# A change to a kernel

A Trainium2 kernel in Tile. Each change is traced through the code before it is run; then its result is given, and at the end why.

## The inputs

From the reference program:

~~~python
kernel_name = 'mk_flamingo_gated_d2_seqx_r8_79eb75'
~~~

The reference program's inputs, by name, type and shape:

~~~text
x: float32 [16, 128, 256]
ctx_2048: float32 [16, 128, 256]
g_xattn: float32 [2]
g_ffn: float32 [2]
L0_xattn_ssm_kernel: float32 [16, 256]
L0_xattn_D: float32 [16]
L0_ffn_w12: float32 [8, 256, 256]
L0_ffn_w3: float32 [8, 256, 128]
L0_ffn_router_w: float32 [8, 256]
L0_ffn_expert_bias: float32 [8]
L0_ffn_sw1: float32 [1024, 256]
L0_ffn_sw2: float32 [1024, 256]
L0_ffn_sw3: float32 [256, 1024]
L1_ffn_Wr: float32 [32, 256]
L1_ffn_br: float32 [32]
L1_ffn_W1: float32 [32, 128, 256]
L1_ffn_W2: float32 [32, 256, 128]
L1_ffn_Ws1: float32 [256, 256]
L1_ffn_Ws2: float32 [256, 256]
~~~

## The kernel

This version passes the check below.

~~~python
from contextlib import ExitStack
import numpy as np
import concourse.bass as bass
import concourse.tile as tile
from concourse import mybir
from concourse._compat import with_exitstack
from concourse.masks import make_causal_mask, make_identity
F32 = mybir.dt.float32
I32 = mybir.dt.int32
U32 = mybir.dt.uint32
AF = mybir.ActivationFunctionType
ALU = mybir.AluOpType
AX = mybir.AxisListType
P = 128
B = 16
D = 256
KC = D // P
EPS = 1e-5
NEG = -3.0e38
CH = 4
NCHUNK = B // CH
TOK = CH * P
SSM_H, SSM_I = 16, 8
HALF = B // 2
E0, SH0 = 8, 8
E1, SH1, TOPK1, G1 = 32, 2, 6, 8
NE1 = E1 + SH1
SPLIT1 = 16
NH, HD = 16, 16
@with_exitstack
def flamingo(ctx: ExitStack, tc: tile.TileContext, a: dict, out: bass.AP):
    nc = tc.nc
    V, S, G, T = nc.vector, nc.scalar, nc.gpsimd, nc.tensor
    base = ctx.enter_context(tc.tile_pool(name="base", bufs=1))
    wpool = ctx.enter_context(tc.tile_pool(name="weights", bufs=1))
    small = ctx.enter_context(tc.tile_pool(name="small", bufs=3))
    psum = ctx.enter_context(tc.tile_pool(name="psum", bufs=2, space=bass.MemoryType.PSUM))
    def bank(tag, name, bufs):
        return psum.tile([P, 512], F32, tag=tag, name=name, bufs=bufs)
    xs = [base.tile([P, D], F32, tag=f"x{b}", name=f"x{b}") for b in range(B)]
    cs = [base.tile([P, D], F32, tag=f"c{b}", name=f"c{b}") for b in range(B)]
    cT = [base.tile([P, KC, HALF, P], F32, tag=f"cT{i}", name=f"cT{i}") for i in range(2)]
    def row(name, n):
        t = base.tile([P, n], F32, tag=name, name=name)
        nc.scalar.dma_start(out=t, in_=bass.AP(tensor=a[name].tensor, offset=0, ap=[[0, P], [1, n]]))
        return t
    tg_x, tg_f = row("g_xattn", 2), row("g_ffn", 2)
    d_row = row("L0_xattn_D", SSM_H)
    bias0 = row("L0_ffn_expert_bias", E0)
    br1 = row("L1_ffn_br", E1)
    rw0 = base.tile([P, KC, E0], F32, tag="rw0", name="rw0")
    nc.scalar.dma_start(out=rw0, in_=a["rw0"])
    rw1 = base.tile([P, KC, E1], F32, tag="rw1", name="rw1")
    nc.scalar.dma_start(out=rw1, in_=a["rw1"])
    def load_half(i):
        for b in range(i * HALF, (i + 1) * HALF):
            nc.sync.dma_start(out=xs[b], in_=a["x"][b])
        for kc in range(KC):
            nc.sync.dma_start(out=cT[i][:, kc], in_=a["ctxT"][kc, :, i * HALF : (i + 1) * HALF, :])
    ident = base.tile([P, P], F32, tag="ident", name="ident")
    make_identity(nc, ident)
    causal = base.tile([P, P], F32, tag="causal", name="causal")
    make_causal_mask(nc, causal, mask_val=NEG)
    io_i = base.tile([P, E1], I32, tag="io_i", name="io_i")
    G.iota(io_i, pattern=[[1, E1]], base=0, channel_multiplier=0)
    io_f = base.tile([P, E1], F32, tag="io_f", name="io_f")
    V.tensor_copy(io_f, io_i)
    pick = base.tile([P, 2], F32, tag="pick", name="pick")
    V.tensor_reduce(pick, ident.rearrange("p (r m d) -> p m r d", m=2, d=HD), AX.XY, ALU.add)
    S.activation(tg_x, tg_x, AF.Tanh)
    S.activation(tg_f, tg_f, AF.Tanh)
    def norm_T(pool, tiles, dst, label):
        n = len(tiles)
        st = small.tile([P, n, 6], F32, tag="st", name=f"st_{label}")
        mv = small.tile([P, n, 2], F32, tag="mv", name=f"mv_{label}")
        rs = small.tile([P, n], F32, tag="rs", name=f"rs_{label}")
        for i, b in enumerate(tiles):
            V.bn_stats(out=st[:, i, :], in_=xs[b])
            V.bn_aggr(out=mv[:, i, :], in_=st[:, i, :])
        V.tensor_scalar_add(rs, mv[:, :, 1], EPS)
        S.activation(rs, rs, AF.Sqrt)
        V.reciprocal(rs, rs)
        for i in range(0, n, 2):
            tp = bank("tr", f"tp_{label}_{i}", 2)
            for k in range(2):
                xn = pool.tile([P, D], F32, tag="xn", name=f"xn_{label}_{i + k}", bufs=3)
                V.tensor_scalar(
                    xn, xs[tiles[i + k]], mv[:, i + k, 0:1], rs[:, i + k : i + k + 1], ALU.subtract, ALU.mult
                )
                for kc in range(KC):
                    at = (k * KC + kc) * P
                    T.transpose(tp[:, at : at + P], xn[:, kc * P : (kc + 1) * P], ident)
            S.copy(dst(i // 2), tp.rearrange("p (k c t) -> p k c t", k=2, c=KC))
    with tc.tile_pool(name="conv", bufs=2) as cv:
        toe = [cv.tile([P, 4, D], F32, tag=f"toe{i}", name=f"toe{i}", bufs=1) for i in range(SSM_H // 4)]
        load_half(0)
        han = []
        for i in range(SSM_H // 2):
            u = cv.tile([P, 2, D], F32, tag="han", name=f"han{i}")
            nc.sync.dma_start(
                out=u,
                in_=bass.AP(tensor=a["ssm_rev"].tensor, offset=i * 2 * (P + D), ap=[[1, P], [P + D, 2], [1, D]]),
            )
            han.append(u)
        load_half(1)
        wB = wpool.tile([P, KC, 2, SH0 * P], F32, tag="wB", name="sw12")
        nc.sync.dma_start(out=wB[:, :, 0], in_=a["sw1"])
        nc.sync.dma_start(out=wB[:, :, 1], in_=a["sw2"])
        wC = wpool.tile([P, SH0 + E0, D], F32, tag="wC", name="sw3w3")
        nc.sync.dma_start(out=wC[:, :SH0], in_=a["sw3"])
        nc.sync.dma_start(out=wC[:, SH0:], in_=a["w3"])
        wA = wpool.tile([P, KC, E0, D], F32, tag="wA", name="w12")
        nc.sync.dma_start(out=wA, in_=a["w12"])
        for b in range(B):
            nc.sync.dma_start(out=cs[b], in_=a["ctx"][b])
        eye2 = cv.tile([P, D], F32, tag="eye2", name="eye2", bufs=1)
        V.memset(eye2, 0.0)
        V.tensor_copy(eye2[:, :P], ident)
        for h in range(SSM_H):
            V.scalar_tensor_tensor(
                toe[h // 4][:, h % 4, :], eye2, d_row[:, h : h + 1], han[h // 2][:, h % 2, ::-1], ALU.mult, ALU.add
            )
        def prepare(i):
            qT = cv.tile([P, KC, HALF, P], F32, tag="qT", name=f"qT{i}")
            norm_T(
                cv,
                list(range(i * HALF, (i + 1) * HALF)),
                lambda j: qT[:, :, 2 * j : 2 * j + 2, :].rearrange("p c k t -> p k c t"),
                f"conv{i}",
            )
            return qT
        def convolve(i, qT):
            oT = cv.tile([P, KC, HALF, P], F32, tag="oT", name=f"oT{i}")
            n = HALF * SSM_I
            for h in range(SSM_H):
                hs = slice(h * SSM_I, (h + 1) * SSM_I)
                kv = cv.tile([P, KC, HALF, SSM_I, SSM_I], F32, tag="kv", name=f"kv{i}_{h}", bufs=2)
                full = [P, HALF, SSM_I, SSM_I]
                for kc in range(KC):
                    c = cT[i][:, kc, :, hs]
                    G.tensor_tensor(
                        kv[:, kc], c.unsqueeze(3).to_broadcast(full), c.unsqueeze(2).to_broadcast(full), ALU.mult
                    )
                t = toe[h // 4][:, h % 4]
                for lb in range(KC):
                    y = bank("mm", f"y{i}_{h}_{lb}", 4)
                    for kc in range(lb + 1):
                        off = (lb - kc) * P
                        T.matmul(
                            y,
                            lhsT=t[:, off : off + P],
                            rhs=kv[:, kc].rearrange("p b i j -> p (b i j)"),
                            start=(kc == 0),
                            stop=(kc == lb),
                        )
                    pr = cv.tile([P, n, SSM_I], F32, tag="pr", name=f"pr{i}_{h}_{lb}", bufs=3)
                    V.tensor_tensor(
                        pr.rearrange("p (b j) i -> p b j i", b=HALF),
                        y.rearrange("p (b i j) -> p b j i", b=HALF, i=SSM_I),
                        qT[:, lb, :, hs].unsqueeze(2).to_broadcast(full),
                        ALU.mult,
                    )
                    V.tensor_reduce(
                        oT[:, lb, :, hs], pr.rearrange("p (b j) i -> p b j i", b=HALF), AX.X, ALU.add
                    )
            for j in range(HALF):
                b = i * HALF + j
                tp = bank("tr", f"to{b}", 2)
                for lb in range(KC):
                    T.transpose(tp[:, lb * P : (lb + 1) * P], oT[:, lb, j, :], ident)
                V.scalar_tensor_tensor(xs[b], tp[:, :D], tg_x[:, 0:1], xs[b], ALU.mult, ALU.add)
        qTs = [prepare(i) for i in range(2)]
        for i in range(2):
            convolve(i, qTs[i])
    work = ctx.enter_context(tc.tile_pool(name="work", bufs=2))
    def chunk_T(c, label):
        xT = work.tile([P, KC, TOK], F32, tag="xT", name=f"xT_{label}{c}")
        norm_T(
            work,
            list(range(c * CH, (c + 1) * CH)),
            lambda j: xT[:, :, 2 * j * P : 2 * (j + 1) * P].rearrange("p c (k t) -> p k c t", k=2),
            f"{label}{c}",
        )
        return xT
    def router(xT, rw, ne, label):
        lg = bank("tr", f"lg_{label}", 2)
        for t in range(CH):
            for kc in range(KC):
                T.matmul(
                    lg[:, t * ne : (t + 1) * ne],
                    lhsT=xT[:, kc, t * P : (t + 1) * P],
                    rhs=rw[:, kc, :],
                    start=(kc == 0),
                    stop=(kc == KC - 1),
                )
        return lg[:, : CH * ne].rearrange("p (t e) -> p t e", t=CH)
    def top_mask(score, n, k, label):
        m8 = small.tile([P, CH, 8], F32, tag="m8", name=f"m8_{label}")
        i8 = small.tile([P, CH, 8], U32, tag="i8", name=f"i8_{label}")
        for t in range(CH):
            V.max(m8[:, t, :], score[:, t, :])
            V.max_index(i8[:, t, :], m8[:, t, :], score[:, t, :])
        f8 = small.tile([P, CH, 8], F32, tag="f8", name=f"f8_{label}")
        V.tensor_copy(f8, i8)
        eq = small.tile([P, CH, k, n], F32, tag=f"eq{n}_{k}", name=f"eq_{label}", bufs=1)
        mask = small.tile([P, CH, n], F32, tag=f"mask{n}", name=f"mask_{label}")
        V.tensor_tensor(
            eq,
            io_f[:, :n].unsqueeze(1).unsqueeze(1).to_broadcast([P, CH, k, n]),
            f8[:, :, :k].unsqueeze(3).to_broadcast([P, CH, k, n]),
            ALU.is_equal,
        )
        V.tensor_reduce(mask, eq.rearrange("p t k n -> p t n k"), AX.X, ALU.add)
        return mask
    def normalised(s, mask, ne, tiny, scale, tg, label):
        w = small.tile([P, CH, ne], F32, tag=f"w{ne}", name=f"w_{label}")
        V.tensor_tensor(w, s, mask, ALU.mult)
        den = small.tile([P, CH], F32, tag="den", name=f"den_{label}")
        V.tensor_reduce(den, w, AX.X, ALU.add)
        V.tensor_scalar_add(den, den, tiny)
        V.reciprocal(den, den)
        V.tensor_scalar(den, den, scale, tg, ALU.mult, ALU.mult)
        gate = small.tile([P, CH, ne], F32, tag=f"gate{ne}", name=f"gate_{label}", bufs=2)
        V.tensor_tensor(gate, w, den.unsqueeze(2).to_broadcast([P, CH, ne]), ALU.mult)
        return gate
    def route0(xT, c):
        lg = router(xT, rw0, E0, f"r0_{c}")
        s = small.tile([P, CH, E0], F32, tag="s0", name=f"s0_{c}")
        S.activation(s, lg, AF.Sigmoid)
        sel = small.tile([P, CH, E0], F32, tag="sel0", name=f"sel0_{c}")
        V.tensor_tensor(sel, s, bias0.unsqueeze(1).to_broadcast([P, CH, E0]), ALU.add)
        mask = top_mask(sel, E0, 2, f"e0_{c}")
        return normalised(s, mask, E0, 1e-9, 1.0, tg_f[:, 0:1], f"r0_{c}")
    def route1(xT, c):
        lg = router(xT, rw1, E1, f"r1_{c}")
        s = small.tile([P, CH, E1], F32, tag="s1", name=f"s1_{c}")
        V.tensor_tensor(s, lg, br1.unsqueeze(1).to_broadcast([P, CH, E1]), ALU.add)
        S.activation(s, s, AF.Sigmoid)
        v = s.rearrange("p t (g q) -> p (t g) q", q=4)
        hi = small.tile([P, CH * G1, 2], F32, tag="hi", name=f"hi_{c}")
        lo = small.tile([P, CH * G1, 2], F32, tag="lo", name=f"lo_{c}")
        V.tensor_tensor(hi, v[:, :, 0:2], v[:, :, 2:4], ALU.max)
        V.tensor_tensor(lo, v[:, :, 0:2], v[:, :, 2:4], ALU.min)
        m1 = small.tile([P, CH * G1], F32, tag="m1", name=f"m1_{c}")
        m2 = small.tile([P, CH * G1], F32, tag="m2", name=f"m2_{c}")
        m3 = small.tile([P, CH * G1], F32, tag="m3", name=f"m3_{c}")
        V.tensor_tensor(m1, hi[:, :, 0], hi[:, :, 1], ALU.max)
        V.tensor_tensor(m2, hi[:, :, 0], hi[:, :, 1], ALU.min)
        V.tensor_tensor(m3, lo[:, :, 0], lo[:, :, 1], ALU.max)
        V.tensor_tensor(m2, m2, m3, ALU.max)
        gw = small.tile([P, CH, G1], F32, tag="gw", name=f"gw_{c}")
        V.tensor_tensor(gw.rearrange("p t g -> p (t g)"), m1, m2, ALU.add)
        gmask = top_mask(gw, G1, 4, f"g1_{c}")
        ms = small.tile([P, CH, E1], F32, tag="ms", name=f"ms_{c}")
        V.tensor_tensor(
            ms.rearrange("p t (g q) -> p (t g) q", q=4),
            v,
            gmask.rearrange("p t g -> p (t g)").unsqueeze(2).to_broadcast([P, CH * G1, 4]),
            ALU.mult,
        )
        mask = top_mask(ms, E1, TOPK1, f"e1_{c}")
        return normalised(s, mask, E1, 1e-20, 2.5, tg_f[:, 1:2], f"r1_{c}")
    def up(w, xT, name):
        ps = bank("mm", name, 4)
        for kc in range(KC):
            T.matmul(ps, lhsT=w(kc), rhs=xT[:, kc, :], start=(kc == 0), stop=(kc == KC - 1))
        return ps
    def down(hids, ws, gate, c, label):
        for t0 in range(0, CH, 2):
            o = bank("o", f"o_{label}_{t0}", 2)
            for k in range(2):
                for j, (h, w) in enumerate(zip(hids, ws)):
                    T.matmul(
                        o[:, k * D : (k + 1) * D],
                        lhsT=h[:, (t0 + k) * P : (t0 + k + 1) * P],
                        rhs=w,
                        start=(j == 0),
                        stop=(j == len(hids) - 1),
                    )
            for k in range(2):
                xb = xs[c * CH + t0 + k]
                V.scalar_tensor_tensor(xb, o[:, k * D : (k + 1) * D], gate(t0 + k), xb, ALU.mult, ALU.add)
    def glu(w1, w2, xT, h, label):
        p1 = up(w1, xT, f"pg_{label}")
        p2 = up(w2, xT, f"pu_{label}")
        s = work.tile([P, TOK], F32, tag="act", name=f"silu_{label}", bufs=3)
        S.activation(s, p1, AF.Silu)
        V.tensor_tensor(h, s, p2, ALU.mult)
    def ffn0(c, xT, gate):
        shared = []
        for j in range(SH0):
            if j % 4 == 0:
                big = work.tile([P, 4, TOK], F32, tag="big", name=f"hs{c}_{j}", bufs=4)
            cols = slice(j * P, (j + 1) * P)
            shared.append(big[:, j % 4, :])
            glu(lambda kc: wB[:, kc, 0, cols], lambda kc: wB[:, kc, 1, cols], xT, shared[j], f"s{c}_{j}")
        pending = lambda: down(
            shared, [wC[:, j, :] for j in range(SH0)], lambda t: tg_f[:, 0:1], c, f"s{c}"
        )
        for e in range(E0):
            h = work.tile([P, TOK], F32, tag="h", name=f"he{c}_{e}", bufs=3)
            glu(lambda kc: wA[:, kc, e, :P], lambda kc: wA[:, kc, e, P:], xT, h, f"e{c}_{e}")
            pending()
            pending = lambda h=h, e=e: down(
                [h], [wC[:, SH0 + e, :]], lambda t: gate[:, t, e : e + 1], c, f"e{c}_{e}"
            )
        pending()
    xT = chunk_T(0, "f0")
    gate = route0(xT, 0)
    for c in range(NCHUNK):
        now = xT, gate
        if c + 1 < NCHUNK:
            xT = chunk_T(c + 1, "f0")
            gate = route0(xT, c + 1)
        ffn0(c, *now)
    n2 = NE1 - SPLIT1
    w1b = wpool.tile([P, KC, SPLIT1, P], F32, tag="wB", name="W1a")
    w2a = wpool.tile([P, SPLIT1, D], F32, tag="wD", name="W2a")
    w1a = wpool.tile([P, KC, n2, P], F32, tag="wA", name="W1b")
    w2b = wpool.tile([P, n2, D], F32, tag="wC", name="W2b")
    nc.sync.dma_start(out=w1b, in_=a["W1"][:, :, :SPLIT1, :])
    nc.sync.dma_start(out=w2a, in_=a["W2"][:, :SPLIT1, :])
    nc.sync.dma_start(out=w1a[:, :, : E1 - SPLIT1], in_=a["W1"][:, :, SPLIT1:, :])
    nc.sync.dma_start(out=w1a[:, :, E1 - SPLIT1 :], in_=a["Ws1"])
    nc.sync.dma_start(out=w2b[:, : E1 - SPLIT1], in_=a["W2"][:, SPLIT1:, :])
    nc.sync.dma_start(out=w2b[:, E1 - SPLIT1 :], in_=a["Ws2"])
    def scores(b, xT):
        kz = work.tile([P, KC, 2, P], F32, tag="kz", name=f"kz{b}")
        for m in range(2):
            V.tensor_scalar_mul(kz[:, :, m, :], cT[b // HALF][:, :, b % HALF, :], pick[:, m : m + 1])
        ex = work.tile([P, NH, P], F32, tag="big", name=f"ex{b}", bufs=4)
        cols = slice((b % CH) * P, (b % CH + 1) * P)
        for r in range(4):
            sc = bank("mm", f"sc{b}_{r}", 4)
            rows = slice(32 * r, 32 * (r + 1))
            for kc in range(KC):
                T.matmul(
                    sc[:, kc * D : (kc + 1) * D],
                    lhsT=xT[rows, kc, cols],
                    rhs=kz[rows, kc].rearrange("p m t -> p (m t)"),
                    start=True,
                    stop=True,
                )
            V.tensor_tensor(
                ex[:, 4 * r : 4 * r + 4, :],
                sc.rearrange("p (h t) -> p h t", t=P),
                causal.unsqueeze(1).to_broadcast([P, 4, P]),
                ALU.add,
            )
        mx = small.tile([P, NH], F32, tag="mx", name=f"mx{b}")
        V.tensor_reduce(mx, ex, AX.X, ALU.max)
        scale = HD**-0.5
        V.tensor_scalar_mul(mx, mx, -scale)
        den = small.tile([P, NH], F32, tag="aden", name=f"aden{b}")
        for i in range(NH):
            S.activation(
                ex[:, i, :], ex[:, i, :], AF.Exp, bias=mx[:, i : i + 1], scale=scale, accum_out=den[:, i : i + 1]
            )
        rd = small.tile([P, NH], F32, tag="rd", name=f"rd{b}")
        V.reciprocal(
            rd.rearrange("p (c r m) -> p r c m", c=KC, m=2), den.rearrange("p (r c m) -> p r c m", c=KC, m=2)
        )
        V.tensor_scalar_mul(rd, rd, tg_x[:, 1:2])
        return ex, rd
    def values(b, ex, rd):
        pT = work.tile([P, NH, P], F32, tag="big", name=f"pT{b}", bufs=4)
        for r in range(4):
            tp = bank("tr", f"pt{b}_{r}", 2)
            for i in range(4):
                T.transpose(tp[:, i * P : (i + 1) * P], ex[:, 4 * r + i, :], ident)
            dst = pT[:, 4 * r : 4 * r + 4, :].rearrange("p h t -> p (h t)")
            (S.copy if r % 2 else V.tensor_copy)(dst, tp)
        o = bank("o", f"av{b}", 2)
        for r in range(4):
            for kc in range(KC):
                for m in range(2):
                    h = 8 * kc + 2 * r + m
                    T.matmul(
                        o[:, h * HD : (h + 1) * HD],
                        lhsT=pT[:, 4 * r + 2 * kc + m, :],
                        rhs=cs[b][:, h * HD : (h + 1) * HD],
                        start=True,
                        stop=True,
                    )
        av = work.tile([P, NH, HD], F32, tag="av", name=f"avs{b}")
        V.tensor_tensor(
            av,
            o[:, :D].rearrange("p (h d) -> p h d", d=HD),
            rd.unsqueeze(2).to_broadcast([P, NH, HD]),
            ALU.mult,
        )
        G.tensor_tensor(xs[b], xs[b], av.rearrange("p h d -> p (h d)"), ALU.add)
    xT = chunk_T(0, "at")
    pending = None
    for b in range(B):
        if b % CH == 0:
            now = xT
            if b + CH < B:
                xT = chunk_T(b // CH + 1, "at")
        got = scores(b, now)
        if pending is not None:
            values(*pending)
        pending = (b, *got)
    values(*pending)
    def hidden1(e, xT, c):
        w = (lambda kc: w1b[:, kc, e, :]) if e < SPLIT1 else (lambda kc: w1a[:, kc, e - SPLIT1, :])
        ps = up(w, xT, f"p1_{c}_{e}")
        r = work.tile([P, TOK], F32, tag="act", name=f"relu_{c}_{e}", bufs=3)
        S.activation(r, ps, AF.Relu)
        h = work.tile([P, TOK], F32, tag="h", name=f"h1_{c}_{e}", bufs=3)
        S.activation(h, r, AF.Square)
        return h
    def ffn1(c, xT, gate):
        pending = None
        for e in range(NE1):
            h = hidden1(e, xT, c)
            if pending is not None:
                pending()
            w = w2a[:, e, :] if e < SPLIT1 else w2b[:, e - SPLIT1, :]
            g = (lambda t, e=e: gate[:, t, e : e + 1]) if e < E1 else (lambda t: tg_f[:, 1:2])
            pending = lambda h=h, w=w, g=g, e=e: down([h], [w], g, c, f"m{c}_{e}")
        pending()
        for b in range(c * CH, (c + 1) * CH):
            nc.sync.dma_start(out=out[b], in_=xs[b])
    xT = chunk_T(0, "f1")
    gate = route1(xT, 0)
    for c in range(NCHUNK):
        now = xT, gate
        if c + 1 < NCHUNK:
            xT = chunk_T(c + 1, "f1")
            gate = route1(xT, c + 1)
        ffn1(c, *now)
def _rows(w):
    w = np.moveaxis(w, -1, 0)
    return np.moveaxis(w.reshape(KC, P, *w.shape[1:]), 0, 1)
def _layout(i):
    blocks = lambda w: np.moveaxis(w.T.reshape(-1, P, w.shape[0]), 0, 1)
    pad = np.zeros((SSM_H, P), np.float32)
    return {
        "x": i["x"],
        "ctx": i["ctx_2048"],
        "ctxT": i["ctx_2048"].transpose(2, 0, 1).reshape(KC, P, B, P),
        "g_xattn": i["g_xattn"],
        "g_ffn": i["g_ffn"],
        "ssm_rev": np.concatenate([i["L0_xattn_ssm_kernel"][:, ::-1], pad], axis=1),
        "L0_xattn_D": i["L0_xattn_D"],
        "L0_ffn_expert_bias": i["L0_ffn_expert_bias"],
        "L1_ffn_br": i["L1_ffn_br"],
        "rw0": _rows(i["L0_ffn_router_w"]),
        "rw1": _rows(i["L1_ffn_Wr"]),
        "w12": _rows(i["L0_ffn_w12"]),
        "w3": i["L0_ffn_w3"].transpose(2, 0, 1),
        "sw1": _rows(i["L0_ffn_sw1"]),
        "sw2": _rows(i["L0_ffn_sw2"]),
        "sw3": blocks(i["L0_ffn_sw3"]),
        "W1": _rows(i["L1_ffn_W1"]),
        "W2": i["L1_ffn_W2"].transpose(2, 0, 1),
        "Ws1": _rows(i["L1_ffn_Ws1"].reshape(SH1, P, D)),
        "Ws2": blocks(i["L1_ffn_Ws2"]),
    }
def kernel(**inputs):
    import concourse.bacc as bacc
    from concourse.bass_utils import run_bass_kernel_spmd
    laid = _layout({k: np.asarray(v) for k, v in inputs.items()})
    nc = bacc.Bacc("TRN2", target_bir_lowering=False, num_devices=1)
    arrays, args = {}, {}
    for name, v in laid.items():
        v = np.ascontiguousarray(v)
        arrays[f"in_{name}"] = v
        args[name] = nc.dram_tensor(f"in_{name}", v.shape, mybir.dt.from_np(v.dtype), kind="ExternalInput").ap()
    out = nc.dram_tensor("out_0", (B, P, D), F32, kind="ExternalOutput").ap()
    with tile.TileContext(nc) as tc:
        flamingo(tc, args, out)
    r = run_bass_kernel_spmd(nc, [arrays], core_ids=[0])
    return r.results[0]["out_0"]
~~~

## The check

Each version is built for the chip and then run in the instruction-level simulator with its race detector on. The run must end, and the outputs must be finite and agree with the reference within bounds. A version can fail by a data race, a semaphore race, a deadlock, NaN or inf, wrong values, a read of memory that it has not written, or a refusal by the build. The simulator fills memory that was never written with NaN and refuses most reads of bytes that still belong to an earlier tile. Tile gives a tile its slot at its first write; tiles of one tag take their slots in the order in which the code first writes them, while other ready work may be reordered; a deadlock over slots is found when the kernel is built. The race detector takes semaphore waits and drains, with what follows from them, as order. Queue order serves between TensorE's matmuls and transposes, except in the row-tile case below; on another engine it does not order a compute instruction's write after an earlier compute instruction's read, whatever the distance. It also counts as data races, when nothing orders them, two engines on one PSUM bank and 32-partition quadrant, reads included; two matmuls from different row tiles of one tiling mode into one bank and quadrant; and two Pool instructions in which different Q7 cores both read or both write the same 16 partitions, the cores being counted from each operand's start partition. A wait on an engine's compute instruction covers its earlier compute instructions. Most reads of SBUF or PSUM bytes last written under another tensor's name are refused, padding included.

## Change 1, to the kernel above

~~~diff
--- before.py
+++ after.py
@@ -7,6 +7,7 @@
 from concourse.masks import make_causal_mask, make_identity
 F32 = mybir.dt.float32
 I32 = mybir.dt.int32
+BF16 = mybir.dt.bfloat16
 U32 = mybir.dt.uint32
 AF = mybir.ActivationFunctionType
 ALU = mybir.AluOpType
@@ -24,8 +25,12 @@
 HALF = B // 2
 E0, SH0 = 8, 8
 E1, SH1, TOPK1, G1 = 32, 2, 6, 8
-NE1 = E1 + SH1
-SPLIT1 = 16
+CAP1 = B * P
+NT1 = B * TOPK1 + E1 - 1
+ROW = D + 2
+W1_ROW = KC * P + D
+W1_END = (E1 + SH1) * W1_ROW
+NACC = 3
 NH, HD = 16, 16
 @with_exitstack
 def flamingo(ctx: ExitStack, tc: tile.TileContext, a: dict, out: bass.AP):
@@ -34,11 +39,11 @@
     base = ctx.enter_context(tc.tile_pool(name="base", bufs=1))
     wpool = ctx.enter_context(tc.tile_pool(name="weights", bufs=1))
     small = ctx.enter_context(tc.tile_pool(name="small", bufs=3))
+    dram = ctx.enter_context(tc.tile_pool(name="dram", bufs=1, space=bass.MemoryType.DRAM))
     psum = ctx.enter_context(tc.tile_pool(name="psum", bufs=2, space=bass.MemoryType.PSUM))
     def bank(tag, name, bufs):
         return psum.tile([P, 512], F32, tag=tag, name=name, bufs=bufs)
     xs = [base.tile([P, D], F32, tag=f"x{b}", name=f"x{b}") for b in range(B)]
-    cs = [base.tile([P, D], F32, tag=f"c{b}", name=f"c{b}") for b in range(B)]
     cT = [base.tile([P, KC, HALF, P], F32, tag=f"cT{i}", name=f"cT{i}") for i in range(2)]
     def row(name, n):
         t = base.tile([P, n], F32, tag=name, name=name)
@@ -67,9 +72,35 @@
     V.tensor_copy(io_f, io_i)
     pick = base.tile([P, 2], F32, tag="pick", name="pick")
     V.tensor_reduce(pick, ident.rearrange("p (r m d) -> p m r d", m=2, d=HD), AX.XY, ALU.add)
+    before_me = base.tile([P, P], BF16, tag="before_me", name="before_me")
+    V.memset(before_me, 1.0)
+    G.affine_select(
+        out=before_me, in_=before_me, pattern=[[1, P]], compare_op=ALU.is_gt, fill=0.0, base=0, channel_multiplier=-1
+    )
+    ones_b = base.tile([P, P], BF16, tag="ones_b", name="ones_b")
+    V.memset(ones_b, 1.0)
+    cum = [base.tile([P, E1], BF16, tag="cum0", name="cum_start")]
+    V.memset(cum[0], 0.0)
+    region = base.tile([P, E1], F32, tag="region", name="region")
+    V.tensor_scalar_mul(region, io_f, float(CAP1))
+    pi = base.tile([P, 1], I32, tag="pi", name="pi")
+    G.iota(pi, pattern=[[0, 1]], base=0, channel_multiplier=1)
+    pf = base.tile([P, 1], F32, tag="pf", name="pf")
+    V.tensor_copy(pf, pi)
+    aside = base.tile([P, 1], I32, tag="aside", name="aside")
+    G.iota(aside, pattern=[[0, 1]], base=B * P, channel_multiplier=1)
+    tokens = base.tile([P, B], I32, tag="tokens", name="tokens")
+    G.iota(tokens, pattern=[[P, B]], base=0, channel_multiplier=1)
+    sent = dram.tile([(E1 + 1) * CAP1, ROW], F32, tag="sent", name="sent")
+    acc = [dram.tile([(B + 1) * P, D], F32, tag=f"acc{i}", name=f"acc{i}") for i in range(NACC)]
+    zero = base.tile([P, D], F32, tag="zero", name="zero")
+    G.memset(zero, 0.0)
+    for i in range(NACC):
+        for b in range(B + 1):
+            nc.scalar.dma_start(out=acc[i][b * P : (b + 1) * P, :], in_=zero)
     S.activation(tg_x, tg_x, AF.Tanh)
     S.activation(tg_f, tg_f, AF.Tanh)
-    def norm_T(pool, tiles, dst, label):
+    def norm_T(pool, tiles, dst, label, keep=None):
         n = len(tiles)
         st = small.tile([P, n, 6], F32, tag="st", name=f"st_{label}")
         mv = small.tile([P, n, 2], F32, tag="mv", name=f"mv_{label}")
@@ -83,7 +114,15 @@
         for i in range(0, n, 2):
             tp = bank("tr", f"tp_{label}_{i}", 2)
             for k in range(2):
-                xn = pool.tile([P, D], F32, tag="xn", name=f"xn_{label}_{i + k}", bufs=3)
+                xn = pool.tile(
+                    [P, D],
+                    F32,
+                    tag="xn" if keep is None else "xnk",
+                    name=f"xn_{label}_{i + k}",
+                    bufs=3 if keep is None else CH,
+                )
+                if keep is not None:
+                    keep.append(xn)
                 V.tensor_scalar(
                     xn, xs[tiles[i + k]], mv[:, i + k, 0:1], rs[:, i + k : i + k + 1], ALU.subtract, ALU.mult
                 )
@@ -103,16 +142,17 @@
             )
             han.append(u)
         load_half(1)
-        wB = wpool.tile([P, KC, 2, SH0 * P], F32, tag="wB", name="sw12")
+        wts = wpool.tile([P, W1_END], F32, tag="w", name="wts0")
+        wB = wts[:, : KC * 2 * SH0 * P].rearrange("p (c k n) -> p c k n", c=KC, k=2)
         nc.sync.dma_start(out=wB[:, :, 0], in_=a["sw1"])
         nc.sync.dma_start(out=wB[:, :, 1], in_=a["sw2"])
-        wC = wpool.tile([P, SH0 + E0, D], F32, tag="wC", name="sw3w3")
+        at = KC * 2 * SH0 * P
+        wC = wts[:, at : at + (SH0 + E0) * D].rearrange("p (b n) -> p b n", n=D)
+        at += (SH0 + E0) * D
         nc.sync.dma_start(out=wC[:, :SH0], in_=a["sw3"])
         nc.sync.dma_start(out=wC[:, SH0:], in_=a["w3"])
-        wA = wpool.tile([P, KC, E0, D], F32, tag="wA", name="w12")
+        wA = wts[:, at : at + KC * E0 * D].rearrange("p (c e n) -> p c e n", c=KC, e=E0)
         nc.sync.dma_start(out=wA, in_=a["w12"])
-        for b in range(B):
-            nc.sync.dma_start(out=cs[b], in_=a["ctx"][b])
         eye2 = cv.tile([P, D], F32, tag="eye2", name="eye2", bufs=1)
         V.memset(eye2, 0.0)
         V.tensor_copy(eye2[:, :P], ident)
@@ -174,7 +214,7 @@
             convolve(i, qTs[i])
     work = ctx.enter_context(tc.tile_pool(name="work", bufs=2))
     def chunk_T(c, label):
-        xT = work.tile([P, KC, TOK], F32, tag="xT", name=f"xT_{label}{c}")
+        xT = work.tile([P, KC, TOK], F32, tag="xT", name=f"xT_{label}{c}", bufs=3)
         norm_T(
             work,
             list(range(c * CH, (c + 1) * CH)),
@@ -194,7 +234,7 @@
                     stop=(kc == KC - 1),
                 )
         return lg[:, : CH * ne].rearrange("p (t e) -> p t e", t=CH)
-    def top_mask(score, n, k, label):
+    def top_mask(score, n, k, label, full=False):
         m8 = small.tile([P, CH, 8], F32, tag="m8", name=f"m8_{label}")
         i8 = small.tile([P, CH, 8], U32, tag="i8", name=f"i8_{label}")
         for t in range(CH):
@@ -211,7 +251,7 @@
             ALU.is_equal,
         )
         V.tensor_reduce(mask, eq.rearrange("p t k n -> p t n k"), AX.X, ALU.add)
-        return mask
+        return (m8, eq, mask) if full else mask
     def normalised(s, mask, ne, tiny, scale, tg, label):
         w = small.tile([P, CH, ne], F32, tag=f"w{ne}", name=f"w_{label}")
         V.tensor_tensor(w, s, mask, ALU.mult)
@@ -258,8 +298,37 @@
             gmask.rearrange("p t g -> p (t g)").unsqueeze(2).to_broadcast([P, CH * G1, 4]),
             ALU.mult,
         )
-        mask = top_mask(ms, E1, TOPK1, f"e1_{c}")
-        return normalised(s, mask, E1, 1e-20, 2.5, tg_f[:, 1:2], f"r1_{c}")
+        m8, eq, mask = top_mask(ms, E1, TOPK1, f"e1_{c}", full=True)
+        den = small.tile([P, CH], F32, tag="den", name=f"den_r1_{c}")
+        V.tensor_reduce(den, m8[:, :, :TOPK1], AX.X, ALU.add)
+        V.tensor_scalar_add(den, den, 1e-20)
+        V.reciprocal(den, den)
+        V.tensor_scalar(den, den, 2.5, tg_f[:, 1:2], ALU.mult, ALU.mult)
+        gate = small.tile([P, CH, TOPK1], F32, tag="gate1", name=f"gate1_{c}", bufs=2)
+        V.tensor_tensor(gate, m8[:, :, :TOPK1], den.unsqueeze(2).to_broadcast([P, CH, TOPK1]), ALU.mult)
+        mb = small.tile([P, CH, E1], BF16, tag="mb", name=f"mb_{c}", bufs=2)
+        V.tensor_copy(mb, mask)
+        ps = bank("tr", f"pos_{c}", 2)
+        for t in range(CH):
+            nxt = base.tile([P, E1], BF16, tag=f"cum{(c * CH + t + 1) % 8}", name=f"cum{c}_{t}")
+            at = slice(t * E1, (t + 1) * E1)
+            T.matmul(ps[:, at], lhsT=before_me, rhs=mb[:, t, :], start=True, stop=False)
+            T.matmul(ps[:, at], lhsT=ones_b, rhs=cum[-1], start=False, stop=True)
+            V.tensor_tensor(nxt, cum[-1], mb[:, t, :], ALU.add)
+            cum.append(nxt)
+        slot = small.tile([P, CH, E1], F32, tag="slot", name=f"slot_{c}", bufs=2)
+        V.tensor_tensor(
+            slot,
+            ps[:, : CH * E1].rearrange("p (t e) -> p t e", t=CH),
+            region.unsqueeze(1).to_broadcast([P, CH, E1]),
+            ALU.add,
+        )
+        V.tensor_tensor(eq, eq, slot.unsqueeze(2).to_broadcast([P, CH, TOPK1, E1]), ALU.mult)
+        dst_f = small.tile([P, CH, TOPK1], F32, tag="dst_f", name=f"dstf_{c}", bufs=2)
+        V.tensor_reduce(dst_f, eq, AX.X, ALU.add)
+        dst = small.tile([P, CH, TOPK1], U32, tag="dst", name=f"dst_{c}", bufs=2)
+        V.tensor_copy(dst, dst_f)
+        return gate, dst
     def up(w, xT, name):
         ps = bank("mm", name, 4)
         for kc in range(KC):
@@ -313,17 +382,11 @@
             xT = chunk_T(c + 1, "f0")
             gate = route0(xT, c + 1)
         ffn0(c, *now)
-    n2 = NE1 - SPLIT1
-    w1b = wpool.tile([P, KC, SPLIT1, P], F32, tag="wB", name="W1a")
-    w2a = wpool.tile([P, SPLIT1, D], F32, tag="wD", name="W2a")
-    w1a = wpool.tile([P, KC, n2, P], F32, tag="wA", name="W1b")
-    w2b = wpool.tile([P, n2, D], F32, tag="wC", name="W2b")
-    nc.sync.dma_start(out=w1b, in_=a["W1"][:, :, :SPLIT1, :])
-    nc.sync.dma_start(out=w2a, in_=a["W2"][:, :SPLIT1, :])
-    nc.sync.dma_start(out=w1a[:, :, : E1 - SPLIT1], in_=a["W1"][:, :, SPLIT1:, :])
-    nc.sync.dma_start(out=w1a[:, :, E1 - SPLIT1 :], in_=a["Ws1"])
-    nc.sync.dma_start(out=w2b[:, : E1 - SPLIT1], in_=a["W2"][:, SPLIT1:, :])
-    nc.sync.dma_start(out=w2b[:, E1 - SPLIT1 :], in_=a["Ws2"])
+    w1 = wpool.tile([P, W1_END], F32, tag="w", name="wts1")
+    for q in range(4):
+        n = E1 * W1_ROW // 4
+        nc.sync.dma_start(out=w1[:, q * n : (q + 1) * n], in_=a["w1e"][:, q * n : (q + 1) * n])
+    nc.sync.dma_start(out=w1[:, E1 * W1_ROW :], in_=a["w1e"][:, E1 * W1_ROW :])
     def scores(b, xT):
         kz = work.tile([P, KC, 2, P], F32, tag="kz", name=f"kz{b}")
         for m in range(2):
@@ -370,6 +433,8 @@
                 T.transpose(tp[:, i * P : (i + 1) * P], ex[:, 4 * r + i, :], ident)
             dst = pT[:, 4 * r : 4 * r + 4, :].rearrange("p h t -> p (h t)")
             (S.copy if r % 2 else V.tensor_copy)(dst, tp)
+        cb = work.tile([P, D], F32, tag="c", name=f"c{b}", bufs=3)
+        nc.sync.dma_start(out=cb, in_=a["ctx"][b])
         o = bank("o", f"av{b}", 2)
         for r in range(4):
             for kc in range(KC):
@@ -378,7 +443,7 @@
                     T.matmul(
                         o[:, h * HD : (h + 1) * HD],
                         lhsT=pT[:, 4 * r + 2 * kc + m, :],
-                        rhs=cs[b][:, h * HD : (h + 1) * HD],
+                        rhs=cb[:, h * HD : (h + 1) * HD],
                         start=True,
                         stop=True,
                     )
@@ -390,6 +455,42 @@
             ALU.mult,
         )
         G.tensor_tensor(xs[b], xs[b], av.rearrange("p h d -> p (h d)"), ALU.add)
+    def hidden1(s, xT, c):
+        at = (E1 + s) * W1_ROW
+        ps = up(lambda kc: w1[:, at + kc * P : at + (kc + 1) * P], xT, f"p1_{c}_{s}")
+        r = work.tile([P, TOK], F32, tag="act", name=f"relu_{c}_{s}", bufs=3)
+        S.activation(r, ps, AF.Relu)
+        h = work.tile([P, TOK], F32, tag="h", name=f"h1_{c}_{s}", bufs=3)
+        S.activation(h, r, AF.Square)
+        return h
+    w_shared = [w1[:, (E1 + s) * W1_ROW + KC * P : (E1 + s + 1) * W1_ROW] for s in range(SH1)]
+    scatters = []
+    def dispatch(c):
+        rows = []
+        xT = work.tile([P, KC, TOK], F32, tag="xT", name=f"xT1_{c}", bufs=3)
+        norm_T(
+            work,
+            list(range(c * CH, (c + 1) * CH)),
+            lambda j: xT[:, :, 2 * j * P : 2 * (j + 1) * P].rearrange("p c (k t) -> p k c t", k=2),
+            f"f1{c}",
+            keep=rows,
+        )
+        gate, dst = route1(xT, c)
+        for t in range(CH):
+            for k in range(TOPK1):
+                row = work.tile([P, ROW], F32, tag="row", name=f"row{c}_{t}_{k}", bufs=6)
+                V.tensor_copy(row[:, :D], rows[t])
+                V.tensor_copy(row[:, D : D + 1].bitcast(I32), tokens[:, c * CH + t : c * CH + t + 1])
+                V.tensor_copy(row[:, D + 1 : D + 2], gate[:, t, k : k + 1])
+                ins = G.indirect_dma_start(
+                    out=sent[:, :],
+                    out_offset=bass.IndirectOffsetOnAxis(ap=dst[:, t, k : k + 1], axis=0),
+                    in_=row,
+                    in_offset=None,
+                )
+                scatters.append(ins)
+        hs = [hidden1(s, xT, c) for s in range(SH1)]
+        down(hs, w_shared, lambda t: tg_f[:, 1:2], c, f"sh{c}")
     xT = chunk_T(0, "at")
     pending = None
     for b in range(B):
@@ -400,41 +501,126 @@
         got = scores(b, now)
         if pending is not None:
             values(*pending)
+            if b % CH == 0:
+                dispatch(b // CH - 1)
         pending = (b, *got)
     values(*pending)
-    def hidden1(e, xT, c):
-        w = (lambda kc: w1b[:, kc, e, :]) if e < SPLIT1 else (lambda kc: w1a[:, kc, e - SPLIT1, :])
-        ps = up(w, xT, f"p1_{c}_{e}")
-        r = work.tile([P, TOK], F32, tag="act", name=f"relu_{c}_{e}", bufs=3)
-        S.activation(r, ps, AF.Relu)
-        h = work.tile([P, TOK], F32, tag="h", name=f"h1_{c}_{e}", bufs=3)
-        S.activation(h, r, AF.Square)
-        return h
-    def ffn1(c, xT, gate):
-        pending = None
-        for e in range(NE1):
-            h = hidden1(e, xT, c)
-            if pending is not None:
-                pending()
-            w = w2a[:, e, :] if e < SPLIT1 else w2b[:, e - SPLIT1, :]
-            g = (lambda t, e=e: gate[:, t, e : e + 1]) if e < E1 else (lambda t: tg_f[:, 1:2])
-            pending = lambda h=h, w=w, g=g, e=e: down([h], [w], g, c, f"m{c}_{e}")
-        pending()
-        for b in range(c * CH, (c + 1) * CH):
-            nc.sync.dma_start(out=out[b], in_=xs[b])
-    xT = chunk_T(0, "f1")
-    gate = route1(xT, 0)
-    for c in range(NCHUNK):
-        now = xT, gate
-        if c + 1 < NCHUNK:
-            xT = chunk_T(c + 1, "f1")
-            gate = route1(xT, c + 1)
-        ffn1(c, *now)
+    dispatch(NCHUNK - 1)
+    for i, ins in enumerate(scatters):
+        for other in scatters[:i]:
+            tc.declare_no_dep(ins.ins, other.ins, reason="no two of the rows sent share a place")
+    ps = bank("tr", "counts", 2)
+    T.matmul(ps[:, :E1], lhsT=ones_b, rhs=cum[-1], start=True, stop=True)
+    cnt = base.tile([P, E1 + 1], F32, tag="cnt", name="cnt")
+    V.memset(cnt, 0.0)
+    V.tensor_copy(cnt[:, :E1], ps[:, :E1])
+    nt_i = base.tile([P, E1], I32, tag="nt_i", name="nt_i")
+    V.tensor_scalar_add(nt_i, cnt[:, :E1], float(P - 1))
+    V.tensor_single_scalar(nt_i, nt_i, 7, op=ALU.logical_shift_right)
+    nt = base.tile([P, E1], F32, tag="nt", name="nt")
+    V.tensor_copy(nt, nt_i)
+    upto = base.tile([P, E1], F32, tag="upto", name="upto")
+    zrow = base.tile([P, E1], F32, tag="zrow", name="zrow")
+    V.memset(zrow, 0.0)
+    V.tensor_tensor_scan(upto, nt, zrow, 0.0, ALU.add, ALU.add)
+    le = base.tile([P, E1], F32, tag="le", name="le")
+    V.tensor_scalar(le, upto, pf, None, ALU.is_le)
+    cols = base.tile([P, 4], F32, tag="cols", name="cols")
+    V.tensor_reduce(cols[:, 0:1], le, AX.X, ALU.add)
+    V.tensor_tensor(nt, nt, le, ALU.mult)
+    V.tensor_reduce(cols[:, 1:2], nt, AX.X, ALU.add)
+    V.tensor_tensor(cols[:, 1:2], pf, cols[:, 1:2], ALU.subtract)
+    oh = base.tile([P, E1], F32, tag="oh", name="oh")
+    V.tensor_scalar(oh, io_f, cols[:, 0:1], None, ALU.is_equal)
+    V.tensor_tensor(oh, oh, cnt[:, :E1], ALU.mult)
+    V.tensor_reduce(cols[:, 2:3], oh, AX.X, ALU.add)
+    V.scalar_tensor_tensor(cols[:, 2:3], cols[:, 1:2], -float(P), cols[:, 2:3], ALU.mult, ALU.add)
+    what = base.tile([P, 3], F32, tag="what", name="what")
+    V.tensor_scalar(what[:, 0:1], cols[:, 0:1], float(CAP1), None, ALU.mult)
+    V.scalar_tensor_tensor(what[:, 0:1], cols[:, 1:2], float(P), what[:, 0:1], ALU.mult, ALU.add)
+    V.tensor_scalar_min(what[:, 0:1], what[:, 0:1], float(E1 * CAP1))
+    V.tensor_scalar(what[:, 1:2], cols[:, 0:1], float(E1 - 1), float(W1_ROW), ALU.min, ALU.mult)
+    V.tensor_copy(what[:, 2:3], cols[:, 2:3])
+    ps = bank("tr", "table", 2)
+    for i in range(3):
+        T.matmul(
+            ps[:, i * P : (i + 1) * P],
+            lhsT=what[:, i : i + 1].to_broadcast([P, P]),
+            rhs=ident,
+            start=True,
+            stop=True,
+        )
+    table = base.tile([P, 2 * P], I32, tag="table", name="table")
+    V.tensor_copy(table, ps[:, : 2 * P])
+    used = base.tile([P, P], I32, tag="used", name="used")
+    V.tensor_scalar(used, ps[:, 2 * P : 3 * P], pf, None, ALU.is_gt)
+    def values_of(engine, at, n, top):
+        return nc.values_load_multi_w_load_instructions(
+            table[0:1, at : at + n],
+            engines=[engine],
+            min_val=0,
+            max_val=top,
+            skip_runtime_bounds_check_because="the table is made of counts that cannot leave it",
+        )[1]
+    GRP = 8
+    for t in range(NT1):
+        if t % GRP == 0:
+            n = min(GRP, NT1 - t)
+            first = values_of(mybir.EngineType.SP, t, n, E1 * CAP1)
+            woff = values_of(mybir.EngineType.PE, P + t, n, (E1 - 1) * W1_ROW)
+        r0, w0 = first[t % GRP], woff[t % GRP]
+        row = work.tile([P, ROW], F32, tag="row", name=f"got{t}", bufs=6)
+        nc.sync.dma_start(out=row, in_=sent[bass.ds(r0, P), :])
+        to = small.tile([P, 1], I32, tag="to", name=f"to{t}", bufs=6)
+        V.tensor_copy(to, aside)
+        V.copy_predicated(to, used[:, t : t + 1], row[:, D : D + 1].bitcast(I32))
+        tp = bank("tr", f"xt{t}", 2)
+        for kc in range(KC):
+            T.transpose(tp[:, kc * P : (kc + 1) * P], row[:, kc * P : (kc + 1) * P], ident)
+        xt = work.tile([P, D], F32, tag="xn", name=f"xts{t}", bufs=3)
+        V.tensor_copy(xt, tp[:, :D])
+        ps = bank("mm", f"eh{t}", 4)
+        for kc in range(KC):
+            T.matmul(
+                ps[:, :P],
+                lhsT=xt[:, kc * P : (kc + 1) * P],
+                rhs=w1[:, bass.ds(w0 + kc * P, P)],
+                start=(kc == 0),
+                stop=(kc == KC - 1),
+            )
+        r = work.tile([P, P], F32, tag="av", name=f"er{t}")
+        S.activation(r, ps[:, :P], AF.Relu)
+        ht = bank("mm", f"et{t}", 4)
+        T.transpose(ht[:, :P], r, ident)
+        h = work.tile([P, P], F32, tag="kz", name=f"ehs{t}")
+        S.activation(h, ht[:, :P], AF.Square)
+        o = bank("o", f"eo{t}", 2)
+        T.matmul(o[:, :D], lhsT=h, rhs=w1[:, bass.ds(w0 + KC * P, D)], start=True, stop=True)
+        y = work.tile([P, D], F32, tag="xnk", name=f"ey{t}", bufs=CH)
+        V.tensor_scalar(y, o[:, :D], row[:, D + 1 : D + 2], None, ALU.mult)
+        G.indirect_dma_start(
+            out=acc[t % NACC][:, :],
+            out_offset=bass.IndirectOffsetOnAxis(ap=to[:, :].bitcast(U32), axis=0),
+            in_=y,
+            in_offset=None,
+            compute_op=ALU.add,
+        )
+    for b in range(B):
+        for i in range(NACC):
+            part = work.tile([P, D], F32, tag="row", name=f"part{b}_{i}", bufs=6)
+            nc.sync.dma_start(out=part, in_=acc[i][b * P : (b + 1) * P, :])
+            V.tensor_tensor(xs[b], xs[b], part, ALU.add)
+        nc.scalar.dma_start(out=out[b], in_=xs[b])
 def _rows(w):
     w = np.moveaxis(w, -1, 0)
     return np.moveaxis(w.reshape(KC, P, *w.shape[1:]), 0, 1)
 def _layout(i):
     blocks = lambda w: np.moveaxis(w.T.reshape(-1, P, w.shape[0]), 0, 1)
+    by_expert = lambda w1, w2: np.concatenate(
+        [np.moveaxis(_rows(w1), 1, 2).reshape(P, -1, KC * P), w2.transpose(2, 0, 1)], axis=2
+    ).reshape(P, -1)
+    ws1 = i["L1_ffn_Ws1"].reshape(SH1, P, D)
+    ws2 = i["L1_ffn_Ws2"].reshape(D, SH1, P).transpose(1, 0, 2)
     pad = np.zeros((SSM_H, P), np.float32)
     return {
         "x": i["x"],
@@ -453,10 +639,7 @@
         "sw1": _rows(i["L0_ffn_sw1"]),
         "sw2": _rows(i["L0_ffn_sw2"]),
         "sw3": blocks(i["L0_ffn_sw3"]),
-        "W1": _rows(i["L1_ffn_W1"]),
-        "W2": i["L1_ffn_W2"].transpose(2, 0, 1),
-        "Ws1": _rows(i["L1_ffn_Ws1"].reshape(SH1, P, D)),
-        "Ws2": blocks(i["L1_ffn_Ws2"]),
+        "w1e": np.concatenate([by_expert(i["L1_ffn_W1"], i["L1_ffn_W2"]), by_expert(ws1, ws2)], axis=1),
     }
 def kernel(**inputs):
     import concourse.bacc as bacc
~~~

### Trace

1. Hunks in order.
- Constants: CAP1 = 2048, NT1 = 16·6+31 = 127, ROW = 258, W1_ROW = 512, W1_END = 34·512 = 17408, NACC = 3.
- Pools: a DRAM pool is added and `cs` is removed.
- Base tiles: `before_me`, `ones_b`, `cum*`, `region`, `pi`/`pf`, `aside`, `tokens` and `zero`, plus DRAM `sent` and three zeroed `acc`.
- `norm_T` gains `keep`, with tag `xnk`.
- Weights become one tile of tag `w`; `xT` gets three slots; `top_mask` can return three tiles.
- `route1` now produces gates and row positions.
- Context tiles load on demand under tag `c`.
- `dispatch` scatters rows to `sent` and runs the shared experts.
- A table is built, 127 expert tiles follow with scatter-adds into `acc`, and a final sum is formed. `_layout` packs `w1e`.

2. Is there SBUF space?
- Weights take 69632 B, the same as 16384·2+18432·2 before.
- `work`: xT 12288, xn 3072, xnk 4096, row 1056·6 = 6336, big 32768, act 6144, h 6144, kz 4096, av 2048, c 3072. Sum 80064.
- `base`: 32768 for xs and cT, 1920 of old small tiles, 4864 new. Sum 39552.
- `small` comes to about 18304.
- The total is 207552 B against about 208 KiB, so it fits with about 5 KiB over. The `conv` pool, near 70 KiB, is smaller than `work`.

3. Do the layer 0 views fit in `wts0`? wB holds 4096 elements, wC 16·256 = 4096 and wA 4096: 12288 ≤ 17408. `wts1` reuses the single slot after the last ffn0 reader, and dispatch reads it only later. Every column of `w1` is written, 4·4096 for the experts and 1024 for the shared ones.

4. Positions. `affine_select` keeps j − p > 0, so the matmul with `before_me` counts earlier partitions in the tile, exclusively. `ones_b` with `cum[-1]` adds all earlier tiles. bf16 `cum` entries are at most 16, hence exact. Groups t = 0..3 share a bank, but each closes before the next opens on the same engine, in columns t·32. The tag `cum0` returns at index 8 and 16, when its old readers are past. Positions are distinct per expert, and `region` separates experts by 2048, the most that one expert can receive.

5. Gates and destinations. `m8` comes from `ms`, which equals `s` where the group is kept. Sixteen experts stay positive, so the top six equal the old masked values. `eq` is [P,4,6,32]; its product with `slot`, summed over X, gives one position below 65536, exact in fp32.

6. Scatter. The row tile is filled in columns 0..255, 256 and 257 before the send. Indices in one DMA are unique because each token has its own place. `declare_no_dep` removes order among the 384 sends, whose real bytes are disjoint. Whether the later reads of `sent` wait for all of them rests on the builder's access history, which is not printed.

7. Slots. xT at b = 4: at1 and at2 are live and f1_0 takes the third; at b = 8 earlier ones are free. `xnk` has four slots for four rows, released after the row copies. `row`, `act` and `h` have only short lives. No cycle is seen.

8. Table. nt = (cnt+127)>>7, and the scan gives inclusive sums. For p, e = number of `upto` ≤ p, j = p − earlier tiles, remainder = cnt[e] − 128j. Past the last tile, e = 32: start clipped to 65536, weights clipped to 31·512, remainder ≤ 0. The sum of nt is at most 96+31 = 127 = NT1. Row 65536+127 lies inside the 67584 rows of `sent`. The broadcast matmul with `ident` reproduces each column as a row, values at most 65536.

9. Expert trip. Tile 0 begins at row 0 of expert 0. `got0` reads 128 rows of `sent`. Who wrote them? Only the scatters, and only cnt[0] of them. If cnt[e] = 384 exactly, all are written; in general the last tile of each expert has unwritten rows. In a middle trip a last tile with remainder 40 reads 88 rows that nothing wrote. Any trip past the real tile count reads rows 65536..65663, region E1, which no scatter can reach. `zero` is sent only to `acc`, never to `sent`.

10. What happens to those rows?
- `to` is safe: it starts as `aside`, and `copy_predicated` changes it only where `used` is set.
- But `T.transpose(..., row[:, kc * P : ...], ident)` takes all 128 partitions, unused ones included. As a pass-through transpose it keeps NaN in its own token column; as an arithmetic identity product it would spread NaN × 0 to every token.
- The matmul with `lhsT=xt` gives NaN for those tokens, then Relu, Square and `o` follow, and `y` multiplies by a NaN gate.
- `y` lands in `acc` rows 2048+p, which the final loop does not read.
- With confined NaNs the output is finite, yet NaN arises in compute instructions on the way. The simulator fills unwritten memory with NaN, so the values are present unless counts happen to be all multiples of 128 with 127 tiles needed. Those two cannot both hold, since exact multiples need only 96 tiles.

11. Scatter-add. Used tokens in a tile are unique, and `aside` rows 2048..2175 are disjoint from them and inside 2176 rows. Two adds into one `acc` share a tile, so Tile orders them. The Trainium skill's DMA page says that an accumulate beside another access of the same bytes needs the earlier semaphore; no declaration removes that here.

12. Engines and memories. The GpSimd iota, memset, affine_select and scatters touch SBUF or DRAM only. VectorE reads at most one PSUM operand per instruction. bf16 matmuls pair bf16 with bf16. Register-based offsets are on SP for DMA and PE for matmul, each loaded for its engine.

13. Weighing. Routing, table, capacity and accumulation hold. The remaining fault is certain on every schedule: unwritten rows of `sent` enter transposes, matmuls and activations as NaN. The forecast is a failure by NaN on the way, with a pass possible if only outputs are tested and the transpose confines it. An uncovered order between scatters and reads ranks below.

Verdict before the run: it produces NaN or inf (chance of passing: 42 in 100).

### Result

The version produced NaN or inf.

~~~text
NonfiniteError: sent_134 has 23736 nan elements, 71.875%
~~~

## Trying a fix

Step 9 found it. The message's 23736 NaN elements are 92 rows of 258, 71.875% of the 128 rows that one `sent[bass.ds(r0, P), :]` load takes: only 36 were scattered. A repair must write all 67584 rows before the scatters, because tile tails depend on runtime counts.

~~~diff
--- before.py
+++ after.py
@@ -94,9 +94,13 @@
     sent = dram.tile([(E1 + 1) * CAP1, ROW], F32, tag="sent", name="sent")
     acc = [dram.tile([(B + 1) * P, D], F32, tag=f"acc{i}", name=f"acc{i}") for i in range(NACC)]
-    zero = base.tile([P, D], F32, tag="zero", name="zero")
+    zero = base.tile([P, ROW], F32, tag="zero", name="zero")
     G.memset(zero, 0.0)
+    nc.scalar.dma_start(
+        out=sent[:, :].rearrange("(n p) r -> p n r", p=P),
+        in_=zero.unsqueeze(1).to_broadcast([P, (E1 + 1) * CAP1 // P, ROW]),
+    )
     for i in range(NACC):
         for b in range(B + 1):
-            nc.scalar.dma_start(out=acc[i][b * P : (b + 1) * P, :], in_=zero)
+            nc.scalar.dma_start(out=acc[i][b * P : (b + 1) * P, :], in_=zero[:, :D])
     S.activation(tg_x, tg_x, AF.Tanh)
     S.activation(tg_f, tg_f, AF.Tanh)
~~~

One DMA writes 528 blocks of 128 rows, region E1 included, so unused rows carry zeros and a zero gate. Each engine gets about 4225 descriptors, below 65535, and `zero` grows by 8 bytes before padding. The risk is order: every scatter must still wait for this fill although edges among scatters are removed, and every load must wait for all scatters. The pairwise declarations suggest that the full history is kept, so a pass is more likely. Chance of passing: 73 in 100.

The patched version passed the check.

The patched version passed the whole check; it was not run on a chip. That bears out the fill and shows no race between fill, scatters and loads. It does not show how the builder records their order. The patch cures the fault: padding rows are now defined zeros. It gives up traffic, filling all 67584 rows although 12288 are scattered, and every scatter now follows the complete fill. The fill is wider than the fault needs, and the try overstates it in "must write all 67584 rows". A load starts at row 65536 at most and takes 128 rows, so rows 65664 to 67583 are never loaded, and writing the first 65664 rows would do.

## Why change 1 failed

The rule comes from the task's check: memory never written is NaN. The load itself trips it, whatever `used` later masks. Before the change nothing was exposed to it: the routed experts read `xT` made from all tokens of a chunk, and no buffer was filled according to runtime counts.

On a chip those rows hold leftover bytes. `copy_predicated` keeps their results out of the token rows of `acc`. Whether a leftover NaN could reach other tokens through `T.transpose` depends on the fp32 transpose passing data or multiplying by `ident`; the Trainium skill's TensorE page writes it as `in.T @ identity` and settles no NaN case. Not run.

The trace in hindsight. The forecast was right, and step 9 decided it: its remainder example has the same form as the reported tile.

Step 6 is false in "the 384 sends": 16 token tiles times 6 choices give 96.

Step 13 places the fault where the rows "enter transposes, matmuls and activations as NaN"; the message names `sent` itself, so the check stopped at the read, before those instructions. That settles the doubt in steps 10 and 13 about whether only outputs are tested, and leaves open whether the transpose confines NaN. The order of scatters against later reads, left open in step 6, rested on unprinted lines. The failing run did not settle it; the patched version passed with the race detector on.

To carry over. When dense work becomes fixed 128-row tiles read from a scattered buffer, check who writes the padding rows of each partial tile and of every spare trip; a mask applied after the load does not make the load legal in this check.
